# Group-normalized attention block and rotation-symmetrized 7×7 depthwise convolution, both residual

A Trainium2 kernel in Tile, and a series of changes to it. Each change is traced through the code, then its result is given.

A fast pass, `run(False)`, goes through 16 images under `tc.manual_schedule()`: TensorE computes q, k, v, scores, attention sums and projection, ScalarE takes exponentials without a maximum, and VectorE does statistics, divisions and the convolution taps. Two model clocks, `clock` for TensorE and `vclock` for VectorE, and the heap `later` fix the order in which the code issues work, while semaphores generated from tile accesses order the engines. For channel blocks 2 and 1 of images 14 and 15 the convolution runs on TensorE, fed by padded DRAM copies in `xds` and matrices in `mats`. Scores, projections and these convolutions share three two-bank PSUM slots under tag `"s"`; attention sums use two further banks. The range of the softmax sums decides `again`, and if it is positive, `run(True)` recomputes everything with a subtracted maximum.

## The reference

~~~python
import numpy as np
import jax
import jax.numpy as jnp
def _softmax(x, axis=-1):
    return jax.nn.softmax(x, axis=axis)
def _gelu(x):
    return jax.nn.gelu(x, approximate=True)
def _silu(x):
    return jax.nn.silu(x)
def _sigmoid(x):
    return jax.nn.sigmoid(x)
def _layernorm(x, axis=-1, eps=1e-5):
    m = jnp.mean(x, axis=axis, keepdims=True)
    v = jnp.var(x, axis=axis, keepdims=True)
    return (x - m) / jnp.sqrt(v + eps)
def _scatter_add(tgt, idx, src, axis=0):
    return tgt.at[idx].add(src)
def _segment_sum(src, seg, n):
    return jax.ops.segment_sum(src, seg, n)
kernel_name = 'mk_conv_preact_d2_conv_nchw384_e232f1'
def setup_inputs(seed: int = 0):
    np.random.seed(seed)
    _w = jnp.asarray
    def _rec_inputs():
        import jax
        import jax.numpy as jnp
        _gk = jax.random.key(seed)
        x = -0.0001538 + 1 * jax.random.normal(jax.random.fold_in(_gk, 1), (16, 384, 32, 32), jnp.float32)
        return x
    x = _rec_inputs()
    def _L0_conv_setup():
        import jax, jax.numpy as jnp
        import numpy as np
        B, C, H, W = (16, 384, 32, 32)
        NUM_HEADS = 8
        HEAD_DIM = C // NUM_HEADS
        SCALE = HEAD_DIM ** (-0.5)
        key = jax.random.key(seed)
        k0, k1, k2, k3 = jax.random.split(key, 4)
        s = 0.02
        return {'x': jax.random.normal(k0, (B, C, H, W), dtype=jnp.float32), 'w_qkv': jax.random.normal(k1, (3 * C, C), dtype=jnp.float32) * s, 'w_proj': jax.random.normal(k2, (C, C), dtype=jnp.float32) * s, 'b_proj': jax.random.normal(k3, (C,), dtype=jnp.float32) * s}
    _L0_conv_all = _L0_conv_setup()
    _L0_conv_in = {k: v for k, v in _L0_conv_all.items() if k in ('w_qkv', 'w_proj', 'b_proj', )}
    del _L0_conv_all
    def _L1_conv_setup():
        import jax, jax.numpy as jnp
        import numpy as np
        STRIDE = 1
        PAD = 3
        def _dwconv(x, w, stride, pad):
            C = x.shape[1]
            return jax.lax.conv_general_dilated(x, w, window_strides=(stride, stride), padding=[(pad, pad), (pad, pad)], dimension_numbers=('NCHW', 'OIHW', 'NCHW'), feature_group_count=C)
        key = jax.random.key(seed)
        k1, k2 = jax.random.split(key)
        x = jax.random.normal(k1, (16, 384, 64, 64), dtype=jnp.float32)
        k_sz = 7
        fan_out = 1 * k_sz * k_sz
        std = np.sqrt(2.0 / fan_out).astype(np.float32)
        weight = jax.random.normal(k2, (384, 1, k_sz, k_sz), dtype=jnp.float32) * std
        return {'x': x, 'weight': weight}
    _L1_conv_all = _L1_conv_setup()
    _L1_conv_in = {k: v for k, v in _L1_conv_all.items() if k in ('weight', )}
    del _L1_conv_all
    return {
        "x": x,
        "L0_conv_w_qkv": _L0_conv_in["w_qkv"],
        "L0_conv_w_proj": _L0_conv_in["w_proj"],
        "L0_conv_b_proj": _L0_conv_in["b_proj"],
        "L1_conv_weight": _L1_conv_in["weight"],
    }
def reference(x, L0_conv_w_qkv, L0_conv_w_proj, L0_conv_b_proj, L1_conv_weight):
    import jax
    import jax.numpy as jnp
    def _L0_conv_ref(x, w_qkv, w_proj, b_proj):
        import jax, jax.numpy as jnp
        import numpy as np
        B, C, H, W = (16, 384, 32, 32)
        NUM_HEADS = 8
        HEAD_DIM = C // NUM_HEADS
        SCALE = HEAD_DIM ** (-0.5)
        b, c, h, w = x.shape
        n = h * w
        xt = x.reshape(b, c, n).transpose(0, 2, 1)
        qkv = jnp.einsum('bnc,oc->bno', xt, w_qkv)
        qkv = qkv.reshape(b, n, 3, NUM_HEADS, HEAD_DIM).transpose(2, 0, 3, 1, 4)
        q, k, v = (qkv[0], qkv[1], qkv[2])
        attn = jnp.einsum('bhnd,bhmd->bhnm', q, k) * SCALE
        attn = jax.nn.softmax(attn, axis=-1)
        out = jnp.einsum('bhnm,bhmd->bhnd', attn, v)
        out = out.transpose(0, 2, 1, 3).reshape(b, n, c)
        out = jnp.einsum('bnc,oc->bno', out, w_proj) + b_proj
        return out.transpose(0, 2, 1).reshape(b, c, h, w)
    def _L1_conv_ref(x, weight):
        import jax, jax.numpy as jnp
        import numpy as np
        STRIDE = 1
        PAD = 3
        def _dwconv(x, w, stride, pad):
            C = x.shape[1]
            return jax.lax.conv_general_dilated(x, w, window_strides=(stride, stride), padding=[(pad, pad), (pad, pad)], dimension_numbers=('NCHW', 'OIHW', 'NCHW'), feature_group_count=C)
        w_sym = (weight + jnp.rot90(weight, k=1, axes=(2, 3)) + jnp.rot90(weight, k=2, axes=(2, 3)) + jnp.rot90(weight, k=3, axes=(2, 3))) * 0.25
        return _dwconv(x, w_sym, STRIDE, PAD)
    def _gn(v, G=32, eps=1e-5):
        B_, C_, H_, W_ = v.shape
        g = v.reshape(B_, G, C_ // G, H_, W_)
        m = jnp.mean(g, axis=(2, 3, 4), keepdims=True)
        s = jnp.var(g, axis=(2, 3, 4), keepdims=True)
        return ((g - m) / jnp.sqrt(s + eps)).reshape(v.shape)
    def _ln_c(v, eps=1e-6):
        m = jnp.mean(v, axis=1, keepdims=True)
        s = jnp.var(v, axis=1, keepdims=True)
        return (v - m) / jnp.sqrt(s + eps)
    def _ln_t(v, eps=1e-5):
        m = jnp.mean(v, axis=-1, keepdims=True)
        s = jnp.var(v, axis=-1, keepdims=True)
        return (v - m) / jnp.sqrt(s + eps)
    def _to_tokens(v):
        B_, C_, H_, W_ = v.shape
        return v.reshape(B_, C_, H_ * W_).transpose(0, 2, 1)
    def _from_tokens(t, like):
        B_, C_, H_, W_ = like.shape
        return t.transpose(0, 2, 1).reshape(B_, C_, H_, W_)
    x = x + _L0_conv_ref(_gn(x), L0_conv_w_qkv, L0_conv_w_proj, L0_conv_b_proj)
    x = x + _L1_conv_ref(_gn(x), L1_conv_weight)
    return x
~~~

## The kernel

This version passes the check below.

~~~python
import heapq
from collections import deque
from contextlib import ExitStack
import concourse.bass as bass
import concourse.tile as tile
from concourse import mybir
from concourse.masks import make_identity
from concourse._compat import with_exitstack
F32 = mybir.dt.float32
I32 = mybir.dt.int32
AF = mybir.ActivationFunctionType
ALU = mybir.AluOpType
AX = mybir.AxisListType
P = 128
HEADS = 8
GROUPS = 32
EPS = 1e-5
SUM_LOW, SUM_HIGH = 1e-20, 1e20
def head_rows(C):
    D = C // HEADS
    rows = []
    for t in range(3):
        for j in range(2):
            rows += [(2 * t + j) * D + d for d in range(D)]
            rows += [(6 + j) * D + 16 * t + d for d in range(16)]
    return rows
@with_exitstack
def kernel_body(
    ctx: ExitStack,
    tc: tile.TileContext,
    x: bass.AP,
    w_qk_t: bass.AP,
    w_v_t: bass.AP,
    w_proj_t: bass.AP,
    b_proj: bass.AP,
    w_conv: bass.AP,
    out: bass.AP,
):
    nc = tc.nc
    B, C, H, W = x.shape
    N = H * W
    NK = C // P
    D = C // HEADS
    NP = HEADS // 2
    NT = N // P
    HALF = N // 2
    KS = w_conv.shape[2]
    PAD = KS // 2
    SCALE = D ** (-0.5)
    U = NP * B
    PER = C // GROUPS
    SC = 2 * N // P
    VW = HEADS * (D + 1) + 64 - (D + 1)
    TAPS = sorted(
        ((i - PAD, j - PAD) for i in range(KS) for j in range(KS)), key=lambda t: t != (0, 0)
    )
    consts = ctx.enter_context(tc.tile_pool(name="consts", bufs=1))
    again = consts.tile([1, 1], I32, name="again")
    wsym = consts.tile([P, NK, KS, KS], F32, name="wsym")
    with tc.tile_pool(name="wcpool", bufs=1) as wcpool:
        wc = wcpool.tile([P, NK, KS, KS], F32, name="wc")
        nc.gpsimd.dma_start(
            wc.rearrange("p k i j -> p k (i j)"),
            w_conv.rearrange("(k p) o i j -> p k (o i j)", p=P),
        )
        w90 = wcpool.tile([P, NK, KS, KS], F32, name="w90")
        nc.vector.tensor_tensor(
            w90, wc, wc[:, :, :, ::-1].rearrange("p k a b -> p k b a"), ALU.add
        )
        nc.vector.tensor_tensor(wc, w90, w90[:, :, ::-1, ::-1], ALU.add)
        nc.vector.tensor_scalar(wsym, wc, 0.25, None, ALU.mult)
    def run(general):
        tag = "g" if general else "f"
        with ExitStack() as stack:
            if not general:
                stack.enter_context(tc.manual_schedule())
            def pool(name, bufs, **kw):
                return stack.enter_context(tc.tile_pool(name=f"{name}_{tag}", bufs=bufs, **kw))
            wpool = pool("wpool", 1)
            xpool = pool("xpool", 1)
            rpool = pool("rpool", 6)
            npool = pool("npool", 6)
            qkpool = pool("qkpool", 5)
            epool = pool("epool", 6)
            opool = pool("opool", 6)
            tpool = pool("tpool", 2)
            small = pool("small", 2)
            ddram = pool("ddram", 3, space=bass.MemoryType.DRAM)
            dconv = pool("dconv", 1, space=bass.MemoryType.DRAM)
            ps_s = pool("ps_s", 3, space=bass.MemoryType.PSUM)
            ps_o = pool("ps_o", 2, space=bass.MemoryType.PSUM)
            def psum(name):
                return ps_s.tile([P, 2, HALF], F32, tag="s", name=name)
            xns, x1s, qks, os_, accs, es, xn1s = {}, {}, {}, {}, {}, {}, {}
            xds, shs, pss, mats = {}, {}, {}, {}
            PE_K = [NK - 1, NK - 2]
            PE_TILES = [(b, k) for b in (B - 2, B - 1) for k in PE_K]
            def flat(t):
                return t.rearrange("p h n -> p (h n)")
            def halves(t):
                return t.rearrange("p (h n) -> p h n", h=2)
            def load_x(b):
                xns[b] = xpool.tile([P, NK, N], F32, tag="x", name=f"x_{b}")
                for k in range(NK):
                    nc.sync.dma_start(
                        xns[b][:, k, :], x[b, k * P : (k + 1) * P].rearrange("p h w -> p (h w)")
                    )
            load_x(0)
            wqk = wpool.tile([P, NK, 2, NK, P], F32, name="wqk")
            nc.sync.dma_start(
                wqk.rearrange("p k s t c -> p k (s t c)"), w_qk_t.rearrange("(k p) c -> p k c", p=P)
            )
            wv = wpool.tile([P, NK, C], F32, name="wv")
            nc.sync.dma_start(wv, w_v_t.rearrange("(k p) c -> p k c", p=P))
            wp = wpool.tile([P, NK, C], F32, name="wp")
            nc.sync.dma_start(wp, w_proj_t.rearrange("(k p) c -> p k c", p=P))
            bp = wpool.tile([P, NK], F32, name="bp")
            with nc.allow_non_contiguous_dma(reason="one small vector"):
                nc.sync.dma_start(bp, b_proj.rearrange("(k p) -> p k", p=P))
            mhalf = wpool.tile([GROUPS, 1], F32, name="mhalf")
            nc.gpsimd.memset(mhalf, -0.5)
            sums = wpool.tile([P, U, SC], F32, name="sums")
            vs = []
            for i in range(2):
                t = wpool.tile([P, NT, VW], F32, name=f"v_{i}")
                nc.gpsimd.memset(t, 1.0)
                vs.append(t)
            ident = wpool.tile([P, P], F32, name="ident")
            make_identity(nc, ident)
            eye = wpool.tile([P, P // 4], F32, name="eye")
            wsh = wpool.tile([P, 2, 4, 2, KS], F32, name="wsh")
            class Stats:
                def __init__(self, name):
                    self.name = name
                    self.bs = small.tile([P, NK, 12], F32, tag="bs", name=f"bs_{name}")
                def channels(self, src, k):
                    for h in range(2):
                        nc.vector.bn_stats(
                            self.bs[:, k, 6 * h : 6 * h + 6], src[:, h * HALF : (h + 1) * HALF]
                        )
                def gather(self):
                    ch_d = ddram.tile([C, 12], F32, tag="ch", name=f"ch_{self.name}")
                    nc.gpsimd.dma_start(ch_d.rearrange("(k p) s -> p k s", p=P), self.bs)
                    self.gs = small.tile([GROUPS, PER * 12], F32, tag="gs", name=f"gs_{self.name}")
                    nc.gpsimd.dma_start(self.gs, ch_d.rearrange("(g e) s -> g (e s)", e=PER))
                def groups(self):
                    mv = small.tile([GROUPS, 2], F32, tag="mv", name=f"mv_{self.name}")
                    nc.vector.bn_aggr(mv, self.gs)
                    ve = small.tile([GROUPS, 1], F32, tag="ve", name=f"ve_{self.name}")
                    nc.gpsimd.tensor_scalar(ve, mv[:, 1:2], EPS, None, ALU.add)
                    af = small.tile([GROUPS, 2], F32, tag="af", name=f"af_{self.name}")
                    nc.gpsimd.tensor_tensor(af[:, 0:1], ve, mhalf, ALU.pow)
                    nc.gpsimd.tensor_tensor(af[:, 1:2], mv[:, 0:1], af[:, 0:1], ALU.mult)
                    nc.gpsimd.tensor_scalar(af[:, 1:2], af[:, 1:2], -1.0, None, ALU.mult)
                    gr_d = ddram.tile([GROUPS, PER, 2], F32, tag="gr", name=f"gr_{self.name}")
                    nc.gpsimd.dma_start(
                        gr_d, af.unsqueeze(1).to_broadcast([GROUPS, PER, 2])
                    )
                    self.sc = small.tile([P, NK, 2], F32, tag="sc", name=f"sc_{self.name}")
                    nc.gpsimd.dma_start(
                        self.sc, gr_d.rearrange("g e s -> (g e) s").rearrange("(k p) s -> p k s", p=P)
                    )
                def apply(self, dst, src, k, engine=None):
                    if engine is not None:
                        engine.tensor_scalar(
                            dst, src, self.sc[:, k, 0:1], self.sc[:, k, 1:2], ALU.mult, ALU.add
                        )
                        return
                    nc.scalar.activation(
                        dst,
                        src,
                        AF.Identity,
                        bias=self.sc[:, k, 1:2],
                        scale=self.sc[:, k, 0:1],
                    )
            def qk_step(b, t, s):
                u = NP * b + t
                if s == 0:
                    qks[u] = qkpool.tile([P, 2, N], F32, tag="qk", name=f"qk_{u}")
                ps = psum(f"ps_qk_{u}_{s}")
                for k in range(NK):
                    for h in range(2):
                        nc.tensor.matmul(
                            ps[:, h, :],
                            lhsT=wqk[:, k, s, t, :],
                            rhs=xns[b][:, k, h * HALF : (h + 1) * HALF],
                            start=(k == 0),
                            stop=(k == NK - 1),
                        )
                nc.scalar.copy(halves(qks[u][:, s, :]), ps)
            def qk_rest(b):
                u = NP * b + NK
                qks[u] = qkpool.tile([P, 2, N], F32, tag="qk", name=f"qk_{u}")
                for t in range(NK):
                    for j in range(2):
                        r = 64 * j
                        nc.sync.dma_start(
                            qks[u][r + 16 * t : r + 16 * t + 16],
                            qks[NP * b + t][r + D : r + 64],
                        )
            def v_step(b, t2):
                ps = psum(f"ps_v_{b}_{t2}")
                for j in range(2):
                    t = 2 * t2 + j
                    for k in range(NK):
                        nc.tensor.matmul(
                            ps[:, j, 0:C],
                            lhsT=xns[b][:, k, t * P : (t + 1) * P],
                            rhs=wv[:, k, :],
                            start=(k == 0),
                            stop=(k == NK - 1),
                        )
                for j in range(2):
                    dst = vs[b % 2][:, 2 * t2 + j, 0 : HEADS * (D + 1)]
                    nc.scalar.copy(
                        dst.rearrange("p (h d) -> p h d", d=D + 1)[:, :, 0:D],
                        ps[:, j, 0:C].rearrange("p (h d) -> p h d", d=D),
                    )
            def v_of(u, i, j):
                b, p = divmod(u, NP)
                c = (2 * p + j) * (D + 1)
                return vs[b % 2][:, i, c : c + 64]
            def s_step(n):
                u, h, i = n // (2 * NT), n // NT % 2, n % NT
                ps = psum(f"ps_s_{n}")
                for j in range(2):
                    r = slice(64 * j, 64 * j + D)
                    nc.tensor.matmul(
                        ps[:, j, :],
                        lhsT=qks[u][r, 1, i * P : (i + 1) * P],
                        rhs=qks[u][r, 0, h * HALF : (h + 1) * HALF],
                        start=True,
                        stop=True,
                    )
                es[n] = epool.tile([P, 2, HALF], F32, tag="e", name=f"e_{n}")
                nc.scalar.activation(es[n], ps, AF.Exp, scale=SCALE)
            def av_step(n):
                u, h, i = n // (2 * NT), n // NT % 2, n % NT
                if i == 0:
                    accs[u, h] = ps_o.tile([P, HALF], F32, tag="acc", name=f"acc_{u}_{h}")
                e = es.pop(n)
                for j in range(2):
                    nc.tensor.matmul(
                        accs[u, h][64 * j : 64 * j + 64, :],
                        lhsT=v_of(u, i, j),
                        rhs=e[:, j, :],
                        start=(i == 0),
                        stop=(i == NT - 1),
                    )
            def take(u, h):
                if h == 0:
                    os_[u] = opool.tile([P, N], F32, tag="o", name=f"o_{u}")
                nc.scalar.copy(os_[u][:, h * HALF : (h + 1) * HALF], accs.pop((u, h)))
            def sums_out(u):
                sum_d = ddram.tile([2, N], F32, tag="sum", name=f"sum_{u}")
                for j in range(2):
                    r = 64 * j + D
                    nc.sync.dma_start(sum_d[j : j + 1, :], os_[u][r : r + 1, :])
                nc.sync.dma_start(sums[:, u, :], sum_d.rearrange("j (p c) -> (j p) c", c=SC))
            invs = {}
            def invert(u):
                rec = small.tile([P, SC], F32, tag="rec", name=f"rec_{u}")
                nc.vector.reciprocal(rec, sums[:, u, :])
                inv_d = ddram.tile([2, N], F32, tag="inv", name=f"inv_{u}")
                nc.sync.dma_start(inv_d.rearrange("j (p c) -> (j p) c", c=SC), rec)
                invs[u] = tpool.tile([P, N], F32, tag="t", name=f"inv_{u}")
                for j in range(2):
                    nc.sync.dma_start(
                        invs[u][64 * j : 64 * j + 64, :], inv_d[j : j + 1, :].to_broadcast([64, N])
                    )
            def divide(u):
                b, p = divmod(u, NP)
                nc.vector.tensor_tensor(os_[u], os_[u], invs.pop(u), ALU.mult)
                if p == NP - 1:
                    for t in range(NK):
                        for j in range(2):
                            r = 64 * j
                            nc.sync.dma_start(
                                os_[NP * b + t][r + D : r + 64, :],
                                os_[u][r + 16 * t : r + 16 * t + 16, :],
                            )
            def proj_step(b, o):
                ps = psum(f"ps_proj_{b}_{o}")
                for t in range(NK):
                    for h in range(2):
                        nc.tensor.matmul(
                            ps[:, h, :],
                            lhsT=wp[:, t, o * P : (o + 1) * P],
                            rhs=os_[NP * b + t][:, h * HALF : (h + 1) * HALF],
                            start=(t == 0),
                            stop=(t == NK - 1),
                        )
                x1s[b, o] = rpool.tile([P, N], F32, tag="x1", name=f"x1_{b}_{o}")
                nc.scalar.activation(halves(x1s[b, o]), ps, AF.Identity, bias=bp[:, o : o + 1])
                nc.gpsimd.dma_start(
                    x1s[b, o],
                    x[b, o * P : (o + 1) * P].rearrange("p h w -> p (h w)"),
                    accum_op=ALU.add,
                )
            def region(*ds):
                return [(slice(max(0, -d), H - max(0, d)), slice(max(0, d), H - max(0, -d))) for d in ds]
            def conv_begin(st, b, k, engine):
                xn1s[b, k] = npool.tile([P, N], F32, tag="xn1", name=f"xn1_{b}_{k}")
                st.apply(xn1s[b, k], x1s[b, k], k, engine)
            def conv_tap(b, k, dy, dx):
                (oy, iy), (ox, ix) = region(dy, dx)
                acc = x1s[b, k].rearrange("p (h w) -> p h w", w=W)[:, oy, ox]
                nc.vector.scalar_tensor_tensor(
                    acc,
                    xn1s[b, k].rearrange("p (h w) -> p h w", w=W)[:, iy, ix],
                    wsym[:, k, dy + PAD, dx + PAD : dx + PAD + 1],
                    acc,
                    ALU.mult,
                    ALU.add,
                )
            def conv_end(b, k):
                nc.gpsimd.dma_start(
                    out[b, k * P : (k + 1) * P].rearrange("p h w -> p (h w)"), x1s.pop((b, k))
                )
            SH, CH = 4, P // 4
            ROWS = H // 2 + 4
            XROWS = H + 2 * PAD + 1
            XW = XROWS * W
            def conv_prepare():
                w_d = dconv.tile([C, 2 * SH * KS], F32, tag="w", name="w_d")
                zero = tpool.tile([P, N], F32, tag="t", name="zero")[:, 0 : SH * W]
                nc.gpsimd.memset(zero, 0.0)
                w_rows = w_d.rearrange("(k p) t -> p k t", p=P)
                with nc.allow_non_contiguous_dma(reason="small, once"):
                    nc.gpsimd.dma_start(
                        w_rows[:, :, 0 : KS * KS], wsym.rearrange("p k i j -> p k (i j)")
                    )
                    nc.gpsimd.dma_start(
                        w_rows[:, :, KS * KS :],
                        zero[:, 0 : NK * KS].rearrange("p (k t) -> p k t", k=NK),
                    )
                    for n, k in enumerate(PE_K):
                        for q in range(2 * SH):
                            nc.gpsimd.dma_start(
                                wsh[CH * (q % SH) : CH * (q % SH + 1), n, :, q // SH, :],
                                bass.AP(
                                    w_d.tensor,
                                    w_d.offset + (k * P * 2 * SH + q) * KS,
                                    [[2 * SH * KS, CH], [CH * 2 * SH * KS, SH], [1, KS]],
                                ),
                            )
                for bk in PE_TILES:
                    xds[bk] = dconv.tile([P, XW], F32, tag=f"x_{len(xds)}", name=f"xd_{len(xds)}")
                    nc.gpsimd.dma_start(xds[bk][:, 0 : PAD * W], zero[:, 0 : PAD * W])
                    nc.gpsimd.dma_start(xds[bk][:, (PAD + H) * W :], zero)
                for q in range(SH):
                    src = ident[:, CH * q : CH * (q + 1)]
                    if q == 0:
                        nc.gpsimd.tensor_copy(eye, src)
                    else:
                        nc.gpsimd.tensor_tensor(eye, eye, src, ALU.add)
            def conv_matrices(n, dst):
                dst = dst[:, 0 : SH * 2 * KS * CH].rearrange("p (i t c) -> p i t c", i=SH, c=CH)
                for i in range(SH):
                    nc.vector.tensor_tensor(
                        dst[:, i],
                        eye.unsqueeze(1).to_broadcast([P, 2 * KS, CH]),
                        wsh[:, n, i].rearrange("p b d -> p (b d)").unsqueeze(2).to_broadcast(
                            [P, 2 * KS, CH]
                        ),
                        ALU.mult,
                    )
                mats[PE_K[n]] = dst
            def conv_store(b, k):
                nc.sync.dma_start(xds[b, k][:, PAD * W : (PAD + H) * W], xn1s[b, k])
            def conv_load(b, k, h, a):
                t = qkpool.tile([P, 2, N], F32, tag="qk", name=f"sh_{b}_{k}_{h}_{a}")
                xd = xds[b, k]
                for q in range(SH):
                    nc.sync.dma_start(
                        t[CH * q : CH * (q + 1), :, 0 : ROWS * W],
                        bass.AP(
                            xd.tensor,
                            xd.offset + 2 * a * CH * XW + (h * H // 2 + q) * W,
                            [[XW, CH], [CH * XW, 2], [1, ROWS * W]],
                        ),
                    )
                shs[b, k, h, a] = t
            def conv_on_pe(b, k, h):
                if h == 0:
                    pss[b, k] = psum(f"ps_conv_{b}_{k}")
                order = sorted(
                    ((d0, dx) for d0 in range(2) for dx in range(-PAD, PAD + 1)),
                    key=lambda t: t[1] != 0,
                )
                for n, (d0, dx) in enumerate(order):
                    _, (ox, ix) = region(0, dx)
                    for i in range(SH):
                        src = shs[b, k, h, i // 2][:, i % 2, 0 : ROWS * W]
                        nc.tensor.matmul(
                            pss[b, k][CH * i : CH * (i + 1), h, :].rearrange(
                                "p (y x) -> p y x", x=W
                            )[:, :, ox],
                            lhsT=mats[k][:, i, d0 * KS + dx + PAD, :],
                            rhs=src.rearrange("p (y x) -> p y x", x=W)[
                                :, SH * d0 : SH * d0 + H // 2, ix
                            ],
                            start=(n == 0),
                            stop=(n == len(order) - 1),
                        )
            def conv_on_pe_end(b, k):
                nc.vector.tensor_tensor(
                    halves(x1s[b, k]), pss.pop((b, k)), halves(x1s[b, k]), ALU.add
                )
                conv_end(b, k)
            def exact_step(u, i):
                if i == 0:
                    os_[u] = opool.tile([P, N], F32, tag="o", name=f"o_{u}")
                for j in range(2):
                    r = slice(64 * j, 64 * j + D)
                    ps = psum(f"ps_s_{u}_{i}_{j}")
                    for k in range(2):
                        nc.tensor.matmul(
                            ps[:, k, :],
                            lhsT=qks[u][r, 0, i * P : (i + 1) * P],
                            rhs=qks[u][r, 1, k * HALF : (k + 1) * HALF],
                            start=True,
                            stop=True,
                        )
                    mx = small.tile([P, 1], F32, tag="mx", name=f"mx_{u}_{i}_{j}")
                    nc.vector.tensor_reduce(mx, ps, AX.XY, ALU.max)
                    nc.vector.tensor_scalar(mx, mx, -SCALE, None, ALU.mult)
                    e = epool.tile([P, 2, HALF], F32, tag="e", name=f"e_{u}_{i}_{j}")
                    nc.scalar.activation(e, ps, AF.Exp, bias=mx, scale=SCALE)
                    pt = psum(f"ps_t_{u}_{i}_{j}")
                    for k in range(NT):
                        c = slice(k * P, (k + 1) * P)
                        nc.tensor.transpose(flat(pt)[:, c], flat(e)[:, c], ident)
                    et = epool.tile([P, 2, HALF], F32, tag="e", name=f"et_{u}_{i}_{j}")
                    nc.vector.tensor_copy(et, pt)
                    pa = psum(f"ps_a_{u}_{i}_{j}")
                    rows = slice(64 * j, 64 * j + 64)
                    for k in range(NT):
                        nc.tensor.matmul(
                            pa[rows, 0, 0:P],
                            lhsT=v_of(u, k, j),
                            rhs=flat(et)[:, k * P : (k + 1) * P],
                            start=(k == 0),
                            stop=(k == NT - 1),
                        )
                    nc.scalar.copy(os_[u][rows, i * P : (i + 1) * P], pa[rows, 0, 0:P])
            if general:
                for b in range(B):
                    if b:
                        load_x(b)
                    st = Stats(f"x_{b}")
                    for k in range(NK):
                        st.channels(xns[b][:, k, :], k)
                    st.gather()
                    st.groups()
                    for k in range(NK):
                        st.apply(xns[b][:, k, :], xns[b][:, k, :], k)
                    for t in range(NK):
                        for s in range(2):
                            qk_step(b, t, s)
                    qk_rest(b)
                    for t2 in range(NT // 2):
                        v_step(b, t2)
                    for u in range(NP * b, NP * b + NP):
                        for i in range(NT):
                            exact_step(u, i)
                        sums_out(u)
                        invert(u)
                        divide(u)
                    st = Stats(f"x1_{b}")
                    for o in range(NK):
                        proj_step(b, o)
                        st.channels(x1s[b, o], o)
                    st.gather()
                    st.groups()
                    for k in range(NK):
                        conv_begin(st, b, k, nc.gpsimd)
                        for dy, dx in TAPS:
                            conv_tap(b, k, dy, dx)
                        conv_end(b, k)
                return
            US_STEP, US_TURN, US_QK, US_V, US_PROJ = 1.716, 0.353, 5.3, 4.0, 5.3
            clock, vclock = 0.0, 0.0
            later, count = [], 0
            chains, active = deque(), []
            NS = U * 2 * NT
            GS = 4
            PER_B = 2 * NT * NP
            def now():
                return max(clock, vclock)
            def after(wait, cost, f):
                nonlocal count
                count += 1
                heapq.heappush(later, (now() + wait, count, cost, f))
            def us_tap(dy, dx):
                return ((H - abs(dy)) * (W - abs(dx)) + (130 if len(active) > 1 else 270)) / 940
            def tap():
                while len(active) < NK and chains:
                    active.append([*chains.popleft(), 0])
                if not active:
                    return 0.0
                c = active.pop(0)
                b, k, n = c
                conv_tap(b, k, *TAPS[n])
                c[2] += 1
                took = us_tap(*TAPS[n])
                if c[2] < len(TAPS):
                    active.append(c)
                else:
                    conv_end(b, k)
                return took
            def catch_up(to):
                nonlocal vclock
                while vclock < to:
                    if later and later[0][0] <= vclock:
                        _, _, cost, f = heapq.heappop(later)
                        vclock += cost
                        f()
                        continue
                    took = tap()
                    if took:
                        vclock += took
                    else:
                        vclock = min([to] + [t[0] for t in later[:1]])
            chunks, proj = deque(), deque()
            ready = {}
            x1_stats = {}
            pe_conv, pe_loads = deque(), deque((bk, h, a) for bk in PE_TILES for h in range(2) for a in range(2))
            def issue(c):
                nonlocal clock
                kind, b, i = c
                if kind == "qk":
                    qk_step(b, *divmod(i, 2))
                    clock += US_QK
                elif kind == "rest":
                    qk_rest(b)
                else:
                    v_step(b, i)
                    clock += US_V
                    if i == NT // 2 - 1 and b + 1 < B:
                        begin_x(b + 1)
            x1_made, lims = set(), []
            def project(b):
                nonlocal clock
                x1_made.add(b)
                for o in range(NK):
                    proj_step(b, o)
                    clock += US_PROJ
                    after(8.0, 1.3, lambda o=o: x1_part(b, o))
            def x1_part(b, k):
                if k == 0:
                    x1_stats[b] = Stats(f"x1_{b}")
                st = x1_stats[b]
                st.channels(x1s[b, k], k)
                if k == NK - 1:
                    st.gather()
                    after(7.0, 0.8, lambda: x1_groups(b, st))
            def x1_groups(b, st):
                st.groups()
                after(9.0, 0.0, lambda: x1_chains(b, st))
            def x1_chains(b, st):
                on_pe = [t for t in PE_TILES if t[0] == b]
                for k in range(NK - 1, -1, -1):
                    tail = b == B - 1
                    conv_begin(st, b, k, (nc.vector, nc.gpsimd, None)[k] if tail else nc.gpsimd)
                    if (b, k) in on_pe:
                        conv_store(b, k)
                        pe_conv.extend((b, k, h) for h in range(2))
                after(
                    1.0 if b == B - 1 else 6.0,
                    0.0,
                    lambda: chains.extend((b, k) for k in range(NK) if (b, k) not in on_pe),
                )
            def begin_x(b):
                load_x(b)
                after(10.0, 3.8, lambda: x_channels(b))
            def x_channels(b):
                st = Stats(f"x_{b}")
                for k in range(NK):
                    st.channels(xns[b][:, k, :], k)
                st.gather()
                after(12.0, 0.8, lambda: x_groups(b, st))
            def x_groups(b, st):
                st.groups()
                after(35.0, 0.0, lambda: x_apply(b, st))
            def x_apply(b, st):
                for k in range(NK):
                    st.apply(xns[b][:, k, :], xns[b][:, k, :], k)
                ready[b] = now() + 6.0
            def finish(u):
                sums_out(u)
                after(7.0, 0.3, lambda: finish2(u))
            def finish2(u):
                invert(u)
                after(9.5, 1.3, lambda: finish3(u))
            def finish3(u):
                b, p = divmod(u, NP)
                divide(u)
                if p == NP - 1:
                    proj.append((now() + 4.0, b))
                if u == U - 1:
                    after(0.5, 2.6, check_vector)
            def queue(b):
                chunks.extend(("qk", b, i) for i in range(4))
                chunks.extend(("v", b, i) for i in range(2))
                chunks.extend(("qk", b, i) for i in range(4, 6))
                chunks.extend(("v", b, i) for i in range(2, 4))
                chunks.append(("rest", b, 0))
            st = Stats("x_0")
            for k in range(NK):
                st.channels(xns[0][:, k, :], k)
            st.gather()
            st.groups()
            for k in range(NK):
                engine = (nc.vector, nc.gpsimd, None)[k]
                st.apply(xns[0][:, k, :], xns[0][:, k, :], k, engine)
            ready[0] = 0.0
            queue(0)
            while chunks:
                issue(chunks.popleft())
            vclock = clock
            def check_vector():
                lim = small.tile([P, 2], F32, tag="lim", name="lim")
                every = sums.rearrange("p u c -> p (u c)")
                nc.vector.tensor_reduce(lim[:, 0:1], every, AX.X, ALU.max)
                nc.vector.tensor_reduce(lim[:, 1:2], every, AX.X, ALU.min)
                nc.vector.tensor_scalar(lim[:, 0:1], lim[:, 0:1], SUM_HIGH, None, ALU.is_le)
                nc.vector.tensor_scalar(lim[:, 1:2], lim[:, 1:2], SUM_LOW, None, ALU.is_ge)
                ones = small.tile([P, 1], F32, tag="ones", name="ones")
                nc.vector.memset(ones, 1.0)
                lims.append((ones, lim))
            def check_tensor(pair):
                ones, lim = pair
                ps = psum("ps_again")
                nc.tensor.matmul(ps[0:1, 0, 0:2], lhsT=ones, rhs=lim, start=True, stop=True)
                good = small.tile([1, 1], F32, tag="good", name="good")
                nc.vector.tensor_reduce(good, ps[0:1, 0, 0:2], AX.X, ALU.add)
                nc.vector.tensor_scalar(again, good, -1.0, 2.0 * P, ALU.mult, ALU.add)
            def flat2(t):
                return t.rearrange("p a n -> p (a n)")
            def loads(n):
                while n and pe_loads and pe_loads[0][0] in xn1s:
                    (b, k), h, a = pe_loads.popleft()
                    conv_load(b, k, h, a)
                    n -= 1
            def half_on_pe():
                nonlocal clock
                b, k, h = pe_conv.popleft()
                while (b, k, h, 1) not in shs:
                    loads(1)
                conv_on_pe(b, k, h)
                clock += 12.5
                loads(2)
                if h == 1:
                    after(6.0, 1.2, lambda: conv_on_pe_end(b, k))
            credit = 0.0
            for n0 in range(0, NS, GS):
                b, r = divmod(n0, PER_B)
                if r == 0:
                    while chunks:
                        issue(chunks.popleft())
                    if b + 1 < B:
                        queue(b + 1)
                for n in range(n0, n0 + GS):
                    s_step(n)
                for n in range(n0, n0 + GS):
                    av_step(n)
                    u, h, i = n // (2 * NT), n // NT % 2, n % NT
                    if i == NT - 1:
                        take(u, h)
                        if h == 1:
                            finish(u)
                clock += GS * US_STEP + US_TURN
                credit = min(credit + 12.0 * GS / PER_B, 2.0)
                if proj and proj[0][0] <= clock:
                    project(proj.popleft()[1])
                elif credit >= 2:
                    while chunks and credit >= 1:
                        kind, cb, i = chunks[0]
                        first = {"qk": 2 * NT * (i // 2), "v": 0, "rest": 2 * NT * 3}[kind]
                        if ready.get(cb, 1e9) > clock or r + GS < first:
                            break
                        issue(chunks.popleft())
                        credit -= 1
                catch_up(clock)
                if b == 1 and r == 0:
                    conv_prepare()
                if b == B - 1:
                    if r == 4 * GS:
                        conv_matrices(0, flat2(xpool.tile([P, NK, N], F32, tag="x", name="mat_0")))
                    if r == 6 * GS:
                        conv_matrices(1, flat2(qkpool.tile([P, 2, N], F32, tag="qk", name="mat_1")))
                    if r in (10 * GS, 12 * GS, 14 * GS):
                        loads(1)
            while later or proj or chains or active or pe_conv:
                if proj and proj[0][0] <= clock + 1.0:
                    project(proj.popleft()[1])
                elif pe_conv and (B - 1 in x1_made or pe_conv[0][2] == 0):
                    if pe_conv[0][0] == B - 1 and lims:
                        check_tensor(lims.pop())
                    half_on_pe()
                else:
                    clock = now() + 1.0
                catch_up(clock)
    run(False)
    redo = nc.values_load(again[0:1, 0:1], min_val=0, max_val=2 * P)
    with tc.If(redo > 0):
        run(True)
def kernel(x, L0_conv_w_qkv, L0_conv_w_proj, L0_conv_b_proj, L1_conv_weight):
    import numpy as np
    import concourse.bacc as bacc
    from concourse.bass_utils import run_bass_kernel_spmd
    C = x.shape[1]
    rows = np.array(head_rows(C))
    w_qkv = np.asarray(L0_conv_w_qkv)
    arrays = {
        "x": np.ascontiguousarray(x),
        "w_qk_t": np.ascontiguousarray(w_qkv[np.concatenate([rows, C + rows])].T),
        "w_v_t": np.ascontiguousarray(w_qkv[2 * C :].T),
        "w_proj_t": np.ascontiguousarray(np.asarray(L0_conv_w_proj).T[rows]),
        "b_proj": np.ascontiguousarray(L0_conv_b_proj),
        "w_conv": np.ascontiguousarray(L1_conv_weight),
    }
    nc = bacc.Bacc("TRN2", target_bir_lowering=False, num_devices=1)
    args = [
        nc.dram_tensor(f"in_{name}", a.shape, mybir.dt.from_np(a.dtype), kind="ExternalInput").ap()
        for name, a in arrays.items()
    ]
    out = nc.dram_tensor("out", tuple(x.shape), F32, kind="ExternalOutput").ap()
    with tile.TileContext(nc) as tc:
        kernel_body(tc, *args, out)
    r = run_bass_kernel_spmd(nc, [{f"in_{name}": a for name, a in arrays.items()}], core_ids=[0])
    return r.results[0]["out"]
~~~

## The check

Each version is built for the chip and then run in the instruction-level simulator with its race detector on. The run must end, and the outputs must be finite and agree with the reference within bounds. A version can fail by a data race (a PSUM bank conflict among them), a semaphore race, a deadlock, NaN or inf, wrong values, a read of memory that it has not written, or a refusal by the build. The simulator fills memory that was never written with NaN and refuses most reads of bytes that still belong to an earlier tile. Tile gives a tile its slot at its first write; tiles of one tag take their slots in the order in which the code first writes them, while other ready work may be reordered; a deadlock over slots is found when the kernel is built.

## Change 1, to the kernel above

~~~diff
--- before.py
+++ after.py
@@ -565,7 +565,7 @@
                     conv_begin(st, b, k, (nc.vector, nc.gpsimd, None)[k] if tail else nc.gpsimd)
                     if (b, k) in on_pe:
                         conv_store(b, k)
-                        pe_conv.extend((b, k, h) for h in range(2))
+                        pe_conv.append((b, k))
                 after(
                     1.0 if b == B - 1 else 6.0,
                     0.0,
@@ -598,8 +598,6 @@
                 divide(u)
                 if p == NP - 1:
                     proj.append((now() + 4.0, b))
-                if u == U - 1:
-                    after(0.5, 2.6, check_vector)
             def queue(b):
                 chunks.extend(("qk", b, i) for i in range(4))
                 chunks.extend(("v", b, i) for i in range(2))
@@ -612,14 +610,13 @@
             st.gather()
             st.groups()
             for k in range(NK):
-                engine = (nc.vector, nc.gpsimd, None)[k]
-                st.apply(xns[0][:, k, :], xns[0][:, k, :], k, engine)
+                st.apply(xns[0][:, k, :], xns[0][:, k, :], k)
             ready[0] = 0.0
             queue(0)
             while chunks:
                 issue(chunks.popleft())
             vclock = clock
-            def check_vector():
+            def check_sums():
                 lim = small.tile([P, 2], F32, tag="lim", name="lim")
                 every = sums.rearrange("p u c -> p (u c)")
                 nc.vector.tensor_reduce(lim[:, 0:1], every, AX.X, ALU.max)
@@ -628,9 +625,6 @@
                 nc.vector.tensor_scalar(lim[:, 1:2], lim[:, 1:2], SUM_LOW, None, ALU.is_ge)
                 ones = small.tile([P, 1], F32, tag="ones", name="ones")
                 nc.vector.memset(ones, 1.0)
-                lims.append((ones, lim))
-            def check_tensor(pair):
-                ones, lim = pair
                 ps = psum("ps_again")
                 nc.tensor.matmul(ps[0:1, 0, 0:2], lhsT=ones, rhs=lim, start=True, stop=True)
                 good = small.tile([1, 1], F32, tag="good", name="good")
@@ -643,16 +637,17 @@
                     (b, k), h, a = pe_loads.popleft()
                     conv_load(b, k, h, a)
                     n -= 1
-            def half_on_pe():
+            def tile_on_pe():
                 nonlocal clock
-                b, k, h = pe_conv.popleft()
-                while (b, k, h, 1) not in shs:
-                    loads(1)
-                conv_on_pe(b, k, h)
-                clock += 12.5
-                loads(2)
-                if h == 1:
-                    after(6.0, 1.2, lambda: conv_on_pe_end(b, k))
+                b, k = pe_conv.popleft()
+                for h in range(2):
+                    while (b, k, h, 1) not in shs:
+                        loads(1)
+                    conv_on_pe(b, k, h)
+                    clock += 12.5
+                    loads(2)
+                    catch_up(clock)
+                after(1.0, 1.2, lambda: conv_on_pe_end(b, k))
             credit = 0.0
             for n0 in range(0, NS, GS):
                 b, r = divmod(n0, PER_B)
@@ -692,13 +687,17 @@
                         conv_matrices(1, flat2(qkpool.tile([P, 2, N], F32, tag="qk", name="mat_1")))
                     if r in (10 * GS, 12 * GS, 14 * GS):
                         loads(1)
+            clock += 20.0
+            catch_up(clock)
+            check_sums()
+            tile_on_pe()
             while later or proj or chains or active or pe_conv:
-                if proj and proj[0][0] <= clock + 1.0:
+                if proj:
                     project(proj.popleft()[1])
-                elif pe_conv and (B - 1 in x1_made or pe_conv[0][2] == 0):
-                    if pe_conv[0][0] == B - 1 and lims:
-                        check_tensor(lims.pop())
-                    half_on_pe()
+                    clock += 2.0
+                elif pe_conv:
+                    tile_on_pe()
+                    continue
                 else:
                     clock = now() + 1.0
                 catch_up(clock)
~~~

The change merges the two half-tile convolution steps into `tile_on_pe`, merges the sum checks into `check_sums`, issues both right after the main loop, and normalizes `x_0` entirely on `nc.scalar`. Two things are to be checked: whether `pe_conv` already holds a tile when `tile_on_pe` is first called, and whether each tag `"s"` slot held by `pss` is released without waiting on TensorE work queued behind it.

`x1_chains` appends `(b, k)` to `pe_conv` directly behind `conv_begin` and `conv_store`. For image 14 the delays behind `finish(59)` are 7.0, 9.5 and 4.0 up to `project`, 3 × 5.3 for the projections, then 8.0, 7.0 and 9.0: 60.4 µs, plus waits for group boundaries and a few event costs. Image 15 alone moves `clock` by 16 × 7.217 = 115.5 µs, and `catch_up(clock)` runs every due event. The first `tile_on_pe()` finds `(14, 2), (14, 1)`.

`ps_s` has three slots. `ps_again` is freed by the `tensor_reduce` inside `check_sums`, and each `ps_proj` tile by ScalarE. `ps_conv_14_2` is freed by the VectorE add of `conv_on_pe_end`, due 1.0 µs on, while the first `x1_part` of image 15 is due 5.3 + 8.0 µs on. The add precedes those statistics, and taps ahead of it read earlier projections.

Later adds stand only behind VectorE work whose matmuls were already issued, and `pss` never holds more than two tiles. No slot waits on TensorE work behind it.

Verdict: it passes the check.

Result: the version passed the check.

## Change 2, on top of change 1

This one passes the check and is taken as given; a later change starts from it.

~~~diff
--- before.py
+++ after.py
@@ -539,10 +539,8 @@
                     clock += US_V
                     if i == NT // 2 - 1 and b + 1 < B:
                         begin_x(b + 1)
-            x1_made, lims = set(), []
             def project(b):
                 nonlocal clock
-                x1_made.add(b)
                 for o in range(NK):
                     proj_step(b, o)
                     clock += US_PROJ
~~~

## Change 3, on top of change 2

~~~diff
--- before.py
+++ after.py
@@ -323,7 +323,7 @@
             XW = XROWS * W
             def conv_prepare():
                 w_d = dconv.tile([C, 2 * SH * KS], F32, tag="w", name="w_d")
-                zero = tpool.tile([P, N], F32, tag="t", name="zero")[:, 0 : SH * W]
+                zero = small.tile([P, SH * W], F32, tag="zero", name="zero")
                 nc.gpsimd.memset(zero, 0.0)
                 w_rows = w_d.rearrange("(k p) t -> p k t", p=P)
                 with nc.allow_non_contiguous_dma(reason="small, once"):
~~~

The change gives the `zero` tile in `conv_prepare` a tag of its own in `small`, `SH * W` columns wide, instead of a slot of `tpool` shared with `invs`. Two things are to be checked: whether the per-partition SBUF total of all open pools leaves room for tag `"zero"` at the `bufs` of `small`, and whether `zero` covers every padding row written to `xds`.

`small` is opened with `bufs` of 2, so each tag counts twice. In the fast pass its tags, padded to 32 bytes, are `"bs"` 160, `"gs"` 576, `"rec"` 64 and 32 each for `"mv"`, `"ve"`, `"af"`, `"sc"`, `"lim"`, `"ones"` and `"good"`: 1,024 bytes. A `"zero"` of 128 floats adds 512, and the pool grows from 2,048 to 3,072 bytes per partition.

In front of it stand `consts` and `wpool` with 50,368 bytes, `xpool` with 12,288, four pools of six 4,096-byte slots with 98,304, `qkpool` with 40,960 and `tpool` with 8,192. `tpool` keeps its two slots for `invs`, so nothing shrinks. The sum is 210,112. "SBUF — State Buffer" in the Trainium skill leaves about 208 KiB, 212,992 bytes, usable; some 2,880 bytes are left, less than 3,072.

Each `xds` tile has 39 rows of 32 columns. The DMAs fill the first 96 elements of a partition from `zero[:, 0 : PAD * W]` and the last 128 from all of `zero`, so the padding is covered. The build still cannot place `small`.

Verdict: the build refuses it.

Result: the version was refused by the build.

~~~text
ValueError: Not enough space for pool "small_f" with 3 kb per partition, max_allocated=0 in MemoryType.SB. There was 2.65625 kb per partition left
  Pool allocated at kernel.py:78
  line 728, in kernel: kernel_body(tc, *args, out)
~~~

## Change 4, to the kernel above

~~~diff
--- before.py
+++ after.py
@@ -612,8 +612,7 @@
             st.gather()
             st.groups()
             for k in range(NK):
-                engine = (nc.vector, nc.gpsimd, None)[k]
-                st.apply(xns[0][:, k, :], xns[0][:, k, :], k, engine)
+                st.apply(xns[0][:, k, :], xns[0][:, k, :], k)
             ready[0] = 0.0
             queue(0)
             while chunks:
~~~

The change issues all three normalization steps of `x_0` on `nc.scalar`, where they were split over `nc.vector`, `nc.gpsimd` and `nc.scalar`. Two things are to be checked: whether the `AF.Identity` activation with `scale` and `bias` from `self.sc` computes the same in-place result as `tensor_scalar`, and whether those activations wait on nothing queued behind them on the scalar engine before `qk_step` reads `xns[0]`.

`groups` puts the reciprocal deviation in `af[:, 0:1]` and minus the mean times it in `af[:, 1:2]`; these reach the two columns of `self.sc`. `tensor_scalar` with `ALU.mult, ALU.add` computes the source times column 0 plus column 1. The Trainium skill, under "ScalarE: Activation LUTs", gives an activation as func(scale * in + bias), and here `scale` is column 0, `bias` column 1 and the function `AF.Identity`. Source and destination are the same slice, so each element is replaced by its own result. The two forms agree up to rounding.

The activations read `xns[0]`, loaded by `nc.sync`, and `self.sc`, filled by a DMA from `nc.gpsimd`; they overwrite data that the earlier `bn_stats` on VectorE have read. None of these producers needs ScalarE. The next ScalarE entry is `nc.scalar.copy` of `qk_step`, whose PSUM input comes from matmuls reading all three normalized slices. The wait runs from the copy through TensorE back to activations ahead of it, so no circle forms and the matmuls see normalized data.

Verdict: it passes the check.

Result: the version passed the check.

## Change 5, on top of change 1

~~~diff
--- before.py
+++ after.py
@@ -633,10 +633,9 @@
             def flat2(t):
                 return t.rearrange("p a n -> p (a n)")
             def loads(n):
-                while n and pe_loads and pe_loads[0][0] in xn1s:
+                for _ in range(min(n, len(pe_loads))):
                     (b, k), h, a = pe_loads.popleft()
                     conv_load(b, k, h, a)
-                    n -= 1
             def tile_on_pe():
                 nonlocal clock
                 b, k = pe_conv.popleft()
@@ -645,7 +644,8 @@
                         loads(1)
                     conv_on_pe(b, k, h)
                     clock += 12.5
-                    loads(2)
+                    if pe_loads and pe_loads[0][0] in xn1s:
+                        loads(2)
                     catch_up(clock)
                 after(1.0, 1.2, lambda: conv_on_pe_end(b, k))
             credit = 0.0
~~~

The change removes the `xn1s` test from `loads`, which now issues up to `n` loads, and tests the head of `pe_loads` once before `loads(2)` in `tile_on_pe`. Two things are to be checked: whether `conv_store` has filled `xds` before each main-loop `loads(1)` reads it, and whether the second load of each `loads(2)` also names a tile already stored.

The main loop calls `loads(1)` at `r` = 40, 48 and 56 and takes entries 0 to 2 of `pe_loads`, all of tile `(14, 2)`. By `r` = 40 image 15 has moved `clock` by 11 × 7.217 + 15.9 = 95.3 µs, while the delays from `finish(59)` to `x1_chains` of image 14 sum to 60.4 µs plus waits for group boundaries and small costs. `conv_store` is therefore issued ahead of these loads.

Each tile owns four entries. In tile `(14, 2)` the two `loads(2)` take entries 3 to 6. In the first half of `(14, 1)` the head is entry 7, `((14, 1), 1, 1)`, which passes the test, and `loads(2)` also takes entry 8, `((15, 2), 0, 0)`. The last `catch_up` stopped 2.0 µs behind the projections of image 15; their last `x1_part` is due 8.0 µs behind them and `x1_chains` 16.0 more. No `conv_store(15, 2)` exists yet.

For `q` = 0, `conv_load` reads rows 0 to 19 of `xds[15, 2]`, the third tile made. `conv_prepare` wrote only rows 0 to 2 and 35 to 38, so 17 of 20 rows are unwritten memory.

Verdict: it produces NaN or inf.

Result: the version produced NaN or inf.

~~~text
NonfiniteError: xd_2_961 has 34816 nan elements, 85%
~~~
